# A change to a kernel

A Trainium2 kernel in raw Bass. Each change is traced through the code before it is run; then its result is given, and at the end why.

## The inputs

From the reference program:

~~~python
kernel_name = 'mk_adaln_d2_jaxref_r8_9ad184'
~~~

The reference program's inputs, by name, type and shape:

~~~text
L0_attn_x: float32 [8, 512, 128]
L0_ffn_shared_w1: float32 [512, 128]
L0_ffn_shared_b1: float32 [512]
L0_ffn_shared_w2: float32 [128, 512]
L0_ffn_shared_b2: float32 [128]
L0_ffn_router_w: float32 [8, 128]
L0_ffn_router_b: float32 [8]
L0_ffn_spec_w1: float32 [8, 512, 128]
L0_ffn_spec_b1: float32 [8, 512]
L0_ffn_spec_w2: float32 [8, 128, 512]
L0_ffn_spec_b2: float32 [8, 128]
L0_c: float32 [8, 128]
L0_wmod: float32 [128, 768]
L1_attn_W_qkv: float32 [16, 128, 24]
L1_attn_W_out: float32 [16, 8, 128]
L1_ffn_wf: float32 [128, 128]
L1_ffn_uf: float32 [128, 128]
L1_ffn_bf: float32 [128]
L1_ffn_wi: float32 [128, 128]
L1_ffn_ui: float32 [128, 128]
L1_ffn_bi: float32 [128]
L1_ffn_wc: float32 [128, 128]
L1_ffn_uc: float32 [128, 128]
L1_ffn_bc: float32 [128]
L1_ffn_wo: float32 [128, 128]
L1_ffn_uo: float32 [128, 128]
L1_ffn_bo: float32 [128]
L1_ffn_in_c: float32 [128]
L1_c: float32 [8, 128]
L1_wmod: float32 [128, 768]
~~~

## The kernel

This version passes the check below. Parts that the changes do not touch are left out, as marked.

~~~python
from contextlib import ExitStack
import numpy as np
import concourse.bass as bass
from concourse import mybir
F32 = mybir.dt.float32
F32R = mybir.dt.float32r
BF16 = mybir.dt.bfloat16
ALU = mybir.AluOpType
ACT = mybir.ActivationFunctionType
AX_X = mybir.AxisListType.X
P = 128
NB = 8
S = 512
D = 128
NT = S // P
NE = 9
NR = NE - 1
FF = 512
NC = FF // P
NU = NE * NC
VCH = (3,)
LAG = 3
RING = 6
NH = 16
HD = D // NH
LN_EPS = 1e-5
SIM_EPS = 1e-8
TINY = 1e-37
BIG = 1e30
NPART = 3
KROWS = NPART * NPART * HD
KMAX = KROWS + NPART
VW = 32
FG = 4
MAX_UNITS = [(0, (0, 1, 2, 3)), (1, (0, 1)), (1, (2, 3))] + [(t, (n,)) for t in (2, 3) for n in range(4)]
NM = NH // 4 * len(MAX_UNITS)
UNITS = [u for n in (0, 2) for u in (((n, 0, 0),), ((n, 1, 0), (n, 3, 3 * P)), ((n + 1, 0, 0),),
                                     ((n + 1, 1, 0), (n + 1, 3, 3 * P)), ((n, 2, 0), (n + 1, 2, 2 * P)))]
# ... lines 39 to 46 stand in the diff
A_TH, A_HT, A_COMB, A_RBC, A_EXP, A_OT = 5, 7, 10, 13, 19, 25
P_RSTD1, P_NORM, P_RSTD2 = 1, 8, 28
Y_AT = 8
def wait_low(eng, s, b, i):
    e, c = divmod(i, NC)
    mine = [j for j in range(NC) if (j in VCH) == (c in VCH)]
    eng.wait_ge(s["glv" if c in VCH else "gl"], NE * len(mine) * b + len(mine) * e + mine.index(c) + 1)
class Chain:
    def __init__(self, eng, sem, per, start=0):
        self.eng, self.sem, self.per, self.start = eng, sem, per, start
        self.base, self.n = start, 0
    def batch(self, b):
        assert self.n in (0, self.per), (self.n, self.per)
        self.base, self.n = self.start + b * self.per, 0
    def did(self, ins):
        ins.then_inc(self.sem, 1)
        self.n += 1
    def wait(self):
        self.eng.wait_ge(self.sem, self.base + self.n)
def layer0(nc, ins, X, modT, dram, out, stop):
    modrow_d, comb_d = dram("modrow_d", [NB, 4 * D]), dram("comb_d", [NR, S])
    with ExitStack() as ctx:
        def sb(name, shape, dt=F32):
            return ctx.enter_context(nc.sbuf_tensor(name, shape, dt))
        def sem(name):
            return ctx.enter_context(nc.semaphore("a_" + name))
        ident, ones, rank = sb("ident", [P, P]), sb("ones", [P, P]), sb("rank", [P, NR])
        w1h, w1l = sb("w1h", [P, NE, FF], F32R), sb("w1l", [P, NE, FF], F32R)
        w2h, w2l = sb("w2h", [P, NE, NC, D], F32R), sb("w2l", [P, NE, NC, D], F32R)
        b1, b2 = sb("b1", [P, NE, NC]), sb("b2", [P, NE])
        rw, rb = sb("rw", [P, NR]), sb("rb", [P, NR])
        cT, silu = sb("cT", [P, 2, NB]), sb("silu", [P, 2, NB])
        wmod = sb("wmod", [P, 2, 6, D])
        gmag = sb("gmag", [P, 2, NB])
        modrow, rmag = sb("modrow", [NB, 4, D]), sb("rmag", [NB, 2, D])
        BC = sb("BC", [P, NB, 4, D])
        half, eps, tiny = sb("half", [P, NT]), sb("eps", [P, NT]), sb("tiny", [P, NT])
        xs, x1 = sb("xs", [P, NT, D]), sb("x1", [P, NT, D])
        stats, mv, rstd = sb("stats", [P, NT, 6]), sb("mv", [P, NT, 2]), sb("rstd", [P, NT])
        n_tok, h_tok = sb("n_tok", [P, NT, D]), sb("h_tok", [P, NT, D])
        hT, rbc, oT = sb("hT", [P, S]), sb("rbc", [P, S]), sb("oT", [P, S])
# ... lines 88 to 104 left out
        PS = ctx.enter_context(nc.psum_tensor("PS", [P, 8, 512], F32))
        AUX = PS[:, 0, :]
# ... lines 107 to 123 left out
        def _(sp):
# ... lines 125 to 143 left out
            def share_weights(b):
# ... lines 145 to 147 left out
                if isinstance(b, int) and b == 0:
                    sp.wait_ge(s["wlo"], NE)
                for part, lo, hi in (("wb1", 0, 2), ("wb2", 2, NR)):
                    sp.dma_start(WB[:, lo:hi, :].rearrange("p e n -> p (e n)"),
                                 comb_d[lo:hi].rearrange("(o e) n -> o (e n)", o=1).broadcast_to([P, (hi - lo) * S])
                                 ).then_inc(s[part], 16)
# ... lines 154 to 166 left out
        def _(pool):
# ... lines 168 to 208 left out
            def pair(b, after=True):
                for i in range(NU):
                    low_part(b, i)
                    if after:
# ... lines 213 to 226 left out
        def _(act):
            act.wait_ge(s["early"], EARLY)
            act.activation(silu[:, :, :], cT[:, :, :], ACT.Tanh, scale=0.5).then_inc(s["tanhc"], 1)
            def copy_hT(b):
                act.wait_ge(s["hT_ps"], b + 1)
                act.copy(hT[:, :], AUX).then_inc(s["hT"], 1)
# ... lines 233 to 235 left out
            def copy_norms(b):
                act.wait_ge(s["rbc_ps"], b + 1)
                act.copy(rbc[:, :], AUX).then_inc(s["rbc"], 1)
# ... lines 239 to 242 left out
            def copy_oT(b):
                act.wait_ge(s["oT_ps"], b + 1)
                act.copy(oT[:, :], AUX).then_inc(s["oT"], 1)
# ... lines 246 to 251 left out
            def gelu(b, i):
                e, c = divmod(i, NC)
                act.wait_ge(s["mm1"], NU * b + i + 1)
                if not (isinstance(b, int) and b == 0 and i < RING):
# ... lines 256 to 270 left out
            def pair(b, after=True):
                for i in range(NU):
# ... lines 273 to 277 left out
                    if after:
# ... lines 279 to 291 left out
        def _(pe):
# ... lines 293 to 309 left out
            def dots(b, j):
# ... lines 311 to 313 left out
                if j == 0 and not (isinstance(b, int) and b == 0):
# ... lines 315 to 322 left out
            def attend(b, j):
                pe.wait_ge(s["E"], NT * b + j + 1)
                i = pe.matmul(AUX, h_tok[:, j, :], R[:, j, :], start=(j == 0), stop=(j == NT - 1))
# ... lines 326 to 347 left out
            def first_product(b, i):
# ... lines 349 to 351 left out
                if isinstance(b, int) and b == 0 and c == 0:
                    pe.wait_ge(s["wlo"], e + 1)
                if not (isinstance(b, int) and b == 0 and i < 3):
                    pe.wait_ge(s["g"], NU * b + i - 2)
                cols = slice(c * P, (c + 1) * P)
# ... lines 357 to 359 left out
            def second_product(b, i):
                e, c = divmod(i, NC)
                wait_low(pe, s, b, i)
                if c == 0 and not (isinstance(b, int) and b == 0 and e < 2):
# ... lines 364 to 378 left out
            def pair(b, before=True, after=True):
                for i in range(NU):
# ... lines 381 to 387 left out
                    if before and i == T_Z:
                        transpose_z(b - 1)
                    if after:
# ... lines 391 to 394 left out
                        if T_DOTS <= i < T_DOTS + NT:
                            if before and i == T_DOTS + 1:
# ... lines 397 to 408 left out
            pair(0, before=False)
            with pe.Fori(1, NB - 1) as b:
                pair(b)
            pair(NB - 1, after=False)
            transpose_z(NB - 1)
        @block.vector
        def _(dve):
# ... lines 416 to 449 left out
            def statistics(src):
                for t in range(NT):
                    dve.bn_stats(stats[:, t, :], src[:, t, :])
                dve.drain()
                for t in range(NT):
                    i = dve.bn_aggr(mv[:, t, :], stats[:, t, :])
                i.then_inc(s["stat"], 1)
# ... lines 457 to 463 left out
            def start_tokens(b):
                ch.batch(b)
                dve.wait_ge(s["x_in"], 16 * b + 16)
                statistics(xs)
# ... lines 468 to 487 left out
            def attention_out(b):
# ... lines 489 to 501 left out
                statistics(x1)
# ... lines 503 to 505 left out
            def second_modulation(b):
                dve.wait_ge(s["h2_ps"], b + 1)
                dve.tensor_scalar(h2T[:, :], AUX, modT[:, 0, 4, bass.ds(b, 1)], modT[:, 0, 3, bass.ds(b, 1)], ALU.mult,
                                  ALU.add).then_inc(s["h2T"], 1)
            def split_h2(b):
                dve.wait_ge(s["h2T"], b + 1)
                if not (isinstance(b, int) and b == 0):
# ... lines 513 to 553 left out
            def high_part(b, i):
                dve.wait_ge(s["g"], NU * b + i + 1)
                if not (isinstance(b, int) and b == 0 and i < RING):
# ... lines 557 to 562 left out
            def expert_out(b, e):
                dve.wait_ge(s["mm2"], NU * b + NC * (e + 1))
                if e == 0:
                    if not (isinstance(b, int) and b == 0):
# ... lines 567 to 592 left out
            def pair(b, before=True, after=True):
                for i in range(NU):
# ... lines 595 to 601 left out
                    if before and i == V_Z:
                        finish(b - 1)
                    if after:
# ... lines 605 to 624 left out
                if after:
                    split_h2(b + 1)
                expert_out(b, NE - 1)
            pair(0, before=False)
            with dve.Fori(1, NB - 1) as b:
                pair(b)
            pair(NB - 1, after=False)
            finish(NB - 1)
def layer1(nc, ins, out, X, modT, dram, stop):
    q_d, k_d = dram("q_d", [NPART, HD, NH, S], BF16), dram("k_d", [NPART, NPART, HD, NH, S], BF16)
    mx_d, o_d = dram("mx_d", [NPART, NH * S], BF16), dram("o_d", [2, P, S])
    with ExitStack() as ctx:
        def sb(name, shape, dt=F32):
            return ctx.enter_context(nc.sbuf_tensor(name, shape, dt))
        def sem(name):
            return ctx.enter_context(nc.semaphore("b_" + name))
        eye, one, maskf = sb("eye", [P, P]), sb("one", [P, 1]), sb("maskf", [P, 2, P])
        eye16, mask16, maskT16 = sb("eye16", [P, P], BF16), sb("mask16", [P, P], BF16), sb("maskT16", [P, P], BF16)
        ones16 = sb("ones16", [NPART, S], BF16)
        wq, wout = sb("wq", [P, 3, D]), sb("wout", [P, D])
        wsum, yscale = sb("wsum", [P, 1]), sb("yscale", [P, NB])
        gw, gbias, gbh = sb("gw", [P, 8, D]), sb("gbias", [P, 5]), sb("gbh", [P, 2])
        half, eps = sb("halfb", [P, NT]), sb("epsb", [P, NT])
        stat3, mv3, rstd3 = sb("stat3", [P, NT, 6]), sb("mv3", [P, NT, 2]), sb("rstd3", [P, NT])
        n3 = sb("n3", [P, NT, D])
        h3 = sb("h3", [P, S])
        qf, kf, left = sb("qf", [P, S]), sb("kf", [P, S]), sb("left", [P, S])
        q3, k3 = sb("q3", [P, NPART, S], BF16), sb("k3", [P, NPART, S], BF16)
        QST, KST = sb("QST", [KMAX, 2, NH, S], BF16), sb("KST", [KMAX, 2, NH, S], BF16)
        VA = sb("VA", [P, 2, NT, NH, VW])
        nm = sb("nm", [P, 2, NH, NT])
        nmT, nleft = sb("nmT", [NH * NT, P]), sb("nleft", [NH * NT, P])
        nm3 = sb("nm3", [NH * NT, NPART, P], BF16)
        W = sb("W", [P, 2, UG, S])
        OT = sb("OT", [P, 2, S])
        Z, rz, zT = sb("Z", [P, HD + 1, S // HD]), sb("rz", [P, S // HD]), sb("zT", [P, S])
        stat4, mv4, rstd4 = sb("stat4", [P, NT, 6]), sb("mv4", [P, NT, 2]), sb("rstd4", [P, NT])
        n4 = sb("n4", [P, NT, D])
        h4 = sb("h4", [P, S])
        gates, cst = sb("gates", [P, 3, S]), sb("cst", [P, S])
        keep, new = sb("keep", [P, S]), sb("new", [P, S])
        XO, cu = sb("XO", [P, NB, S]), sb("cu", [P, S])
        PS = ctx.enter_context(nc.psum_tensor("PB", [P, 8, S], F32))
# ... lines 668 to 674 stand in the diff
        block = ctx.enter_context(nc.Block())
        loads = [(eye[:, :], ins["ident"]), (wout[:, :], ins["wout"]),
                 (wq[:, :, :], ins["wq"]), (maskf[:, :, :], ins["mask"]), (gw[:, :, :], ins["gw"]),
                 (gbias[:, :], ins["gbias"])]
        LOADS = 16 * len(loads)
        def bodies(eng, body):
            body(0, 0, False, True, True)
            with eng.Fori(0, (NB - 4) // 2) as r:
                for k in range(2):
                    body(2 * r + k + 1, (k + 1) % 2, True, True, True)
            body(NB - 3, (NB - 3) % 2, True, True, True)
            body(NB - 2, (NB - 2) % 2, True, True, False)
            body(NB - 1, (NB - 1) % 2, True, False, False)
        @block.sync
        def _(sp):
            for dst, src in loads:
                sp.dma_start(dst, src).then_inc(s["loads"], 16)
            sp.wait_ge(s["const"], 1)
            for par in range(2):
                sp.dma_start(KST[KROWS:KMAX, par, :, :],
# ... lines 695 to 716 stand in the diff
                sp.wait_ge(s["mxd"], 16 * b + 16)
                sp.dma_start(QST[KROWS:KMAX, par, :, :].rearrange("p n q -> p (n q)"), mx_d).then_inc(s["mxs"], 16)
            def keep_out(b, bank):
                sp.wait_ge(s[f"po{bank}"], b + 1)
                sp.dma_start(o_d[bank], OT[:, bank, :]).then_inc(s[f"od{bank}"], 16)
            def reshape_out(b, bank):
                sp.wait_ge(s[f"od{bank}"], 16 * b + 16)
                for n in (range(0, 12), range(12, NH))[bank]:
# ... lines 725 to 743 stand in the diff
            with sp.Fori(0, NB // FG) as r:
                for k in range(FG):
                    sp.wait_ge(s["fin"], FG * r + k + 1)
                    sp.dma_start(out[FG * r + k].rearrange("(t p) d -> p t d", p=P),
                                 X[:, FG * r + k, :, :]).then_inc(s["store"], 16)
            sp.wait_ge(s["store"], 16 * NB)
        @block.gpsimd
        def _(pool):
            pool.memset(half[:, :], -0.5)
            pool.memset(eps[:, :], LN_EPS)
            pool.memset(one[:, :], 1.0)
            pool.memset(nm[:, :, :, :], 0.0)
            pool.memset(ones16[:, :], 1.0).then_inc(s["const"], 1)
            pool.memset(VA[:, :, :, :, :], 0.0).then_inc(s["zero"], 1)
            pool.wait_ge(s["zero"], 1)
            for j in range(4):
                c = (j % 3) * (HD + 1) + HD
                i = pool.memset(VA[:, :, :, 4 * j:4 * j + 4, c:c + 1].rearrange("p a k n o -> p (a k) (n o)"), 1.0)
            i.then_inc(s["zero"], 1)
            ch = Chain(pool, s["pool_b"], 1)
            ch4 = Chain(pool, s["dve_p"], 1)
            def inverse_root(ch, dst, src, ready):
                ch.did(pool.tensor_tensor(dst, src, eps[:, :], ALU.add))
                ch.wait()
                pool.tensor_tensor(dst, dst, half[:, :], ALU.pow).then_inc(ready, 1)
            def rstd_third(b):
                ch.batch(b)
                pool.wait_ge(s["st3"], b + 1)
                inverse_root(ch, rstd3[:, :], mv3[:, :, 1], s["rs3"])
            def rstd_fourth(b):
                ch4.batch(b)
                pool.wait_ge(s["st4"], b + 1)
                inverse_root(ch4, rstd4[:, :], mv4[:, :, 1], s["rs4"])
            pool.wait_ge(s["const"], 1)
# ... lines 778 to 787 stand in the diff
        def _(act):
            act.wait_ge(s["loads"], LOADS)
            def copy_q(b):
                act.wait_ge(s["q_ps"], b + 1)
                act.activation(qf[:, :], AUX, ACT.Copy, scale=float(HD) ** -0.5).then_inc(s["qf"], 1)
            def copy_k(b):
                act.wait_ge(s["k_ps"], b + 1)
                act.copy(kf[:, :], AUX).then_inc(s["kf"], 1)
            def exps(b, v):
                j = v // UG
                act.wait_ge(s["sT"], NV * b + v + 1)
                if v % UG == 0 and not (isinstance(b, int) and b == 0 and j < 2):
                    act.wait_ge(s["pv"], 4 * b + j - 1)
                act.activation(W[:, j % 2, v % UG, :], PS[:, 3 + v % 3, :], ACT.Exp).then_inc(s["w"], 1)
            def copy_out(b, bank):
                act.wait_ge(s["pv"], 4 * b + 3 + bank)
                act.copy(OT[:, bank, :], PS[:, OUT[bank], :]).then_inc(s[f"po{bank}"], 1)
            def gate(b, k):
                act.wait_ge(s["g_ps"], 4 * b + k + 1)
                if k == 3:
                    act.activation(XO[:, b, :], AUX, ACT.Identity, bias=gbias[:, 3:4]).then_inc(s["xo"], 1)
                    return
                act.activation(gates[:, k, :], AUX, ACT.Tanh, bias=gbh[:, k:k + 1] if k < 2 else gbias[:, 2:3],
                               scale=0.5 if k < 2 else 1.0).then_inc(s["gate"], 1)
            for b in range(2):
                copy_q(b)
                copy_k(b)
            def body(b, par, before, after, ahead):
                for v in range(NV):
                    exps(b, v)
                    if before and v in GATES:
                        gate(b - 1, GATES.index(v))
                    if ahead and v == C_Q:
                        copy_q(b + 2)
                    if ahead and v == C_K:
                        copy_k(b + 2)
                    if v == C_OUT:
                        copy_out(b, 0)
                copy_out(b, 1)
            bodies(act, body)
            for k in range(4):
                gate(NB - 1, k)
            act.wait_ge(s["cu_ps"], 1)
            act.copy(cu[:, :], PS[:, 4, :]).then_inc(s["cu"], 1)
            with act.Fori(0, NB // FG) as r:
                for k in range(FG):
                    act.wait_ge(s["pre"], FG * r + k + 1)
                    act.activation(W[:, 0, k, :], W[:, 0, k, :], ACT.Tanh).then_inc(s["th"], 1)
        @block.tensor
        def _(pe):
            pe.wait_ge(s["loads"], LOADS)
            pe.wait_ge(s["const"], 1)
            pe.matmul(PS[:, 0, 0:1], wout[:, :], one[:, :], start=True, stop=True).then_inc(s["wsum"], 1)
            def tiles(v):
                return v[:, :].rearrange("p (t q) -> p t q", t=NT)
            def transposes(bank, src, ready):
                for t in range(NT):
                    i = pe.transpose(bank[:, t * P:(t + 1) * P], src[:, t, :], eye[:, :])
                i.then_inc(ready, 1)
# ... lines 847 to 853 stand in the diff
                pe.matmul(AUX, wq[:, 0, :], h3[:, :], start=True, stop=True).then_inc(s["q_ps"], 1)
            def project_k(b):
                pe.wait_ge(s["qf"], b + 1)
                pe.matmul(AUX, wq[:, 1, :], h3[:, :], start=True, stop=True).then_inc(s["k_ps"], 1)
            def project_v(b):
                if isinstance(b, int) and b == 0:
                    pe.wait_ge(s["kf"], 1)
                else:
                    pe.wait_ge(s["nmT"], b)
                for t in range(NT):
                    i = pe.matmul(AUX[:, t * P:(t + 1) * P], h3[:, t * P:(t + 1) * P], wq[:, 2, :], start=True, stop=True)
                i.then_inc(s["v_ps"], 1)
# ... lines 866 to 872 stand in the diff
                for i, n in enumerate(heads):
                    n += 4 * g4
                    c0 = i * cols
                    bank = PS[:, 1 + u % 2, :]
                    pe.matmul(bank[:, c0:c0 + cols], QST[0:KROWS, par, n, t * P:(t + 1) * P], KST[0:KROWS, par, n, 0:cols],
                              start=True, stop=False)
                    last = pe.matmul(bank[:, c0 + t * P:c0 + cols], eye16[:, :], mask16[:, :], start=False, stop=True)
                last.then_inc(s["sc"], 1)
            def transpose_maxima(b):
                pe.wait_ge(s["mx"], NM * b + NM)
                pe.transpose(PS[:, 0, 0:P], nm[:, :, :, :].rearrange("p a n t -> p (a n t)"), eye[:, :]).then_inc(s["nm_ps"], 1)
            def scores(b, par, v):
                if v == 0:
                    pe.wait_ge(s["mxs"], 16 * b + 16)
                    if not (isinstance(b, int) and b == 0):
                        pe.wait_ge(s["w"], NV * b)
                elif v >= 3:
                    pe.wait_ge(s["w"], NV * b + v - 2)
                for n, k, c0 in UNITS[v % UG]:
                    n += 4 * (v // UG)
                    bank, cols = PS[:, 3 + v % 3, :], (NT - k) * P
                    pe.matmul(bank[:, c0:c0 + cols], KST[:, par, n, k * P:(k + 1) * P], QST[:, par, n, k * P:S],
                              start=True, stop=False)
                    last = pe.matmul(bank[:, c0:c0 + P], eye16[:, :], maskT16[:, :], start=False, stop=True)
                last.then_inc(s["sT"], 1)
            def values(b, par, j):
                pe.wait_ge(s["w"], NV * b + UG * (j + 1))
                if j in (0, 3) and not (isinstance(b, int) and b == 0):
                    pe.wait_ge(s[f"po{j // 3}"], b)
                if j == 0:
                    pe.wait_ge(s["va"], b + 1)
                for k in range(NT):
                    for quad in range(4):
                        u, c0 = WHERE[quad, k]
                        last = pe.matmul(PS[32 * quad:32 * quad + 32, OUT[j // 3], k * P:S], VA[:, par, k, 4 * j + quad, :],
                                         W[:, j % 2, u, c0:c0 + (NT - k) * P], start=(k == 0 and j in (0, 3)),
                                         stop=(k == NT - 1 and j >= 2))
                last.then_inc(s["pv"], 1)
            def transpose_out(b):
                pe.wait_ge(s["zT"], b + 1)
                transposes(AUX, tiles(zT), s["x3_ps"])
            def transpose_fourth(b):
                pe.wait_ge(s["n4"], b + 1)
                transposes(AUX, n4, s["h4_ps"])
            def gate_sums(b, k):
                if k == 0:
                    pe.wait_ge(s["h4"], b + 1)
                    pe.wait_ge(s["c"], b + 1)
                else:
                    pe.wait_ge(s["gate"], 3 * b + k)
                i = pe.matmul(AUX, gw[:, 2 * k, :], h4[:, :], start=True, stop=(k == 3))
                if k < 3:
                    i = pe.matmul(AUX, gw[:, 2 * k + 1, :], cst[:, :], start=False, stop=True)
                i.then_inc(s["g_ps"], 1)
            pe.wait_ge(s["eyes"], 1)
            transpose_third(0)
            project_q(0)
            project_k(0)
            project_v(0)
            pe.wait_ge(s["onesrow"], 32)
            transpose_third(1)
            project_q(1)
            project_k(1)
            for u in range(NM):
                row_scores(0, 0, u)
            pe.wait_ge(s["kf"], 2)
            transpose_maxima(0)
            def body(b, par, before, after, ahead):
                for v in range(NV):
                    scores(b, par, v)
                    if v >= UG and (v - C_LAG) % UG == UG - 1:
# ... lines 944 to 967 stand in the diff
            transpose_fourth(NB - 1)
            for k in range(4):
                gate_sums(NB - 1, k)
            pe.wait_ge(s["c"], NB + 1)
            pe.matmul(PS[:, 4, :], gw[:, 7, :], cst[:, :], start=True, stop=True).then_inc(s["cu_ps"], 1)
            with pe.Fori(0, NB // FG) as r:
                for k in range(FG):
                    pe.wait_ge(s["hg"], FG * r + k + 1)
                    transposes(PS[:, k, :], W[:, 0, k, :].rearrange("p (t q) -> p t q", t=NT), s["f_ps"])
        @block.vector
        def _(dve):
            dve.wait_ge(s["loads"], LOADS)
            dve.tensor_copy(eye16[:, :], eye[:, :])
            dve.tensor_copy(mask16[:, :], maskf[:, 0, :])
            dve.tensor_copy(maskT16[:, :], maskf[:, 1, :])
            dve.tensor_scalar(gbh[:, :], gbias[:, 0:2], 0.5, None, ALU.mult).then_inc(s["eyes"], 1)
            dve.memset(cst[:, :], 0.0)
            dve.wait_ge(s["wsum"], 1)
            dve.tensor_copy(wsum[:, :], PS[:, 0, 0:1])
            dve.drain()
            dve.tensor_scalar(yscale[:, :], modT[:, 1, 2, :], wsum[:, 0:1], None, ALU.mult)
            dve.tensor_scalar(cst[:, :], cst[:, :], gbias[:, 4:5], None, ALU.add).then_inc(s["c"], 1)
            fr, mx = Chain(dve, s["dve_f"], 6), Chain(dve, s["dve_m"], 3)
            rec = Chain(dve, s["dve_t"], 3)
            def statistics(b, stats, mv, ready):
                for t in range(NT):
                    dve.bn_stats(stats[:, t, :], X[:, b, t, :])
                dve.drain()
                for t in range(NT):
                    i = dve.bn_aggr(mv[:, t, :], stats[:, t, :])
                i.then_inc(ready, 1)
            def normalize(b, dst, mv, rstd, ready):
                for t in range(NT):
                    i = dve.tensor_scalar(dst[:, t, :], X[:, b, t, :], mv[:, t, 0:1], rstd[:, t:t + 1],
                                          ALU.subtract, ALU.mult)
                i.then_inc(ready, 1)
            def split(ch, parts, src, left, ready):
                ch.did(dve.tensor_copy(parts[:, 0, :], src))
                ch.wait()
                ch.did(dve.tensor_tensor(left, src, parts[:, 0, :], ALU.subtract))
                ch.wait()
# ... lines 1009 to 1011 left out
            def normalize_third(b):
                dve.wait_ge(s["rs3"], b + 1)
                dve.wait_ge(s["st3"], b + 1)
                normalize(b, n3, mv3, rstd3, s["n3"])
            def modulate(b, dst, bank, k, come, ready):
                dve.wait_ge(come, b + 1)
                dve.tensor_scalar(dst[:, :], bank, modT[:, 1, k + 1, bass.ds(b, 1)], modT[:, 1, k, bass.ds(b, 1)],
                                  ALU.mult, ALU.add).then_inc(ready, 1)
            def split_q(b):
                fr.batch(b)
                dve.wait_ge(s["qf"], b + 1)
                if not (isinstance(b, int) and b == 0):
                    dve.wait_ge(s["qd"], 16 * b)
                split(fr, q3, qf[:, :], left[:, :], s["q3"])
            def split_k(b):
                dve.wait_ge(s["kf"], b + 1)
                if not (isinstance(b, int) and b == 0):
                    dve.wait_ge(s["kd"], 48 * b)
                dve.wait_ge(s["q3"], b + 1)
                split(fr, k3, kf[:, :], left[:, :], s["k3"])
            def place_values(b, par):
                dve.wait_ge(s["v_ps"], b + 1)
                v_ps = AUX.rearrange("p (k n h) -> p k n h", k=NT, h=HD)
                for j in range(4):
                    c = (j % 3) * (HD + 1)
                    i = dve.tensor_copy(VA[:, par, :, 4 * j:4 * j + 4, c:c + HD], v_ps[:, :, 4 * j:4 * j + 4, :])
                i.then_inc(s["va"], 1)
            def maxima(b, u):
                g4, (t, heads) = u // len(MAX_UNITS), MAX_UNITS[u % len(MAX_UNITS)]
                dve.wait_ge(s["sc"], NM * b + u + 1)
                n0, k, cols = 4 * g4 + heads[0], len(heads), (t + 1) * P
                dve.tensor_reduce(nm[:, 0, n0:n0 + k, t], PS[:, 1 + u % 2, 0:k * cols].rearrange("p (k q) -> p k q", k=k),
                                  AX_X, ALU.max, negate=True).then_inc(s["mx"], 1)
            def split_maxima(b):
                dve.wait_ge(s["nm_ps"], b + 1)
                dve.tensor_copy(nmT[:, :], PS[0:NH * NT, 0, 0:P]).then_inc(s["nmT"], 1)
                mx.batch(b)
                dve.wait_ge(s["nmT"], b + 1)
                split(mx, nm3, nmT[:, :], nleft[:, :], s["nm3"])
            def scale_out(b):
                dve.wait_ge(s["z"], 16 * NH * b + 16 * NH)
                dve.reciprocal(rz[:, :], Z[:, HD, :])
                dve.drain()
                dve.scalar_tensor_tensor(out=zT[:, :].rearrange("p (r h) -> p h r", h=HD), in0=Z[:, 0:HD, :],
                                         scalar=yscale[:, bass.ds(b, 1)],
                                         in1=rz[:, :].unsqueeze(1).broadcast_to([P, HD, S // HD]),
                                         op0=ALU.mult, op1=ALU.mult).then_inc(s["zT"], 1)
            def add_attention(b):
                dve.wait_ge(s["x3_ps"], b + 1)
                dve.tensor_tensor(X[:, b, :, :], X[:, b, :, :], AUX.rearrange("p (t d) -> p t d", t=NT),
                                  ALU.add).then_inc(s["x3"], 1)
                dve.drain()
                statistics(b, stat4, mv4, s["st4"])
            def normalize_fourth(b):
                dve.wait_ge(s["rs4"], b + 1)
                dve.wait_ge(s["st4"], b + 1)
                normalize(b, n4, mv4, rstd4, s["n4"])
            def recur(b):
                rec.batch(b)
                dve.wait_ge(s["gate"], 3 * b + 3)
                dve.wait_ge(s["g_ps"], 4 * b + 3)
                rec.did(dve.scalar_tensor_tensor(out=keep[:, :], in0=gates[:, 0, :], scalar=1.0, in1=cst[:, :], op0=ALU.add, op1=ALU.mult))
                rec.did(dve.scalar_tensor_tensor(out=new[:, :], in0=gates[:, 1, :], scalar=1.0, in1=gates[:, 2, :], op0=ALU.add, op1=ALU.mult))
                rec.wait()
                rec.did(dve.tensor_tensor(keep[:, :], keep[:, :], new[:, :], ALU.add))
# ... lines 1077 to 1083 stand in the diff
                split_k(b)
            statistics(0, stat3, mv3, s["st3"])
            normalize_third(0)
            project(0)
            dve.wait_ge(s["zero"], 2)
            place_values(0, 0)
            statistics(1, stat3, mv3, s["st3"])
            normalize_third(1)
            project(1)
            for u in range(NM):
# ... lines 1094 to 1113 stand in the diff
                        modulate(b + 2, h3, AUX, 0, s["h3_ps"], s["h3"])
                    if ahead and u == met(C_Q):
# ... lines 1116 to 1121 stand in the diff
            scale_out(NB - 1)
            add_attention(NB - 1)
            normalize_fourth(NB - 1)
            modulate(NB - 1, h4, AUX, 3, s["h4_ps"], s["h4"])
            recur(NB - 1)
            dve.wait_ge(s["cu"], 1)
            dve.wait_ge(s["xo"], NB)
            with dve.Fori(0, NB // FG) as r:
                for k in range(FG):
                    b = FG * r + k
                    dve.tensor_tensor(W[:, 0, k, :], XO[:, b, :], cu[:, :], ALU.add).then_inc(s["pre"], 1)
                for k in range(FG):
                    b = FG * r + k
                    dve.wait_ge(s["th"], b + 1)
                    dve.tensor_scalar(W[:, 0, k, :], W[:, 0, k, :], modT[:, 1, 5, bass.ds(b, 1)], None,
                                      ALU.mult).then_inc(s["hg"], 1)
                for k in range(FG):
                    b = FG * r + k
                    dve.wait_ge(s["f_ps"], b + 1)
                    dve.tensor_tensor(X[:, b, :, :], X[:, b, :, :], PS[:, k, :].rearrange("p (t d) -> p t d", t=NT),
                                      ALU.add).then_inc(s["fin"], 1)
def build(nc, ins, out, stop=None):
    with ExitStack() as ctx:
        X = ctx.enter_context(nc.sbuf_tensor("X", [P, NB, NT, D], F32))
        modT = ctx.enter_context(nc.sbuf_tensor("modT", [P, 2, 6, NB], F32))
        def dram(name, shape, dt=F32):
            return nc.dram_tensor(name, shape, dt, kind="Internal").ap()
        layer0(nc, ins, X, modT, dram, out, stop)
        if stop != "A":
            layer1(nc, ins, out, X, modT, dram, stop)
def host_layout(v):
    a = {k: np.asarray(x) for k, x in v.items()}
    w1 = np.concatenate([a["L0_ffn_shared_w1"][None], a["L0_ffn_spec_w1"]])
    w2 = np.concatenate([a["L0_ffn_shared_w2"][None], a["L0_ffn_spec_w2"]])
    b1 = np.concatenate([a["L0_ffn_shared_b1"][None], a["L0_ffn_spec_b1"]])
    b2 = np.concatenate([a["L0_ffn_shared_b2"][None], a["L0_ffn_spec_b2"]])
    wqkv = a["L1_attn_W_qkv"].reshape(NH, D, 3, HD)
    return {
        "x": a["L0_attn_x"],
        "cT": np.stack([a["L0_c"].T, a["L1_c"].T], 1),
        "wmod": np.stack([a["L0_wmod"], a["L1_wmod"]], 1).reshape(D, 2, 6, D),
# ... lines 1163 to 1168 left out
        "wq": np.stack([wqkv[:, :, 0].transpose(1, 2, 0).reshape(D, NH * HD), wqkv[:, :, 1].transpose(1, 2, 0).reshape(D, NH * HD),
                        wqkv[:, :, 2].transpose(1, 0, 2).reshape(D, NH * HD)], 1),
        "wout": a["L1_attn_W_out"].reshape(NH * HD, D),
        "gw": np.stack([a["L1_ffn_" + n].T for n in ("wf", "uf", "wi", "ui", "wc", "uc", "wo", "uo")], 1),
        "gbias": np.stack([a["L1_ffn_" + n] for n in ("bf", "bi", "bc", "bo", "in_c")], 1),
        "mask": np.stack([np.triu(np.full((P, P), -1e10, np.float32), 1), np.tril(np.full((P, P), -1e10, np.float32), -1)], 1),
# ... lines 1175 to 1191 left out
~~~

## The check

Each version is built for the chip and then run in the instruction-level simulator with its race detector on. The run must end, and the outputs must be finite and agree with the reference within bounds. A version can fail by a data race, a semaphore race, a deadlock, NaN or inf, wrong values, a read of memory that it has not written, or a refusal by the build. The simulator fills memory that was never written with NaN and refuses most reads of bytes that still belong to an earlier tile.

## Change 1, to the kernel above

~~~diff
--- before.py
+++ after.py
@@ -39,8 +39,11 @@
 WHERE = {(n, k): (u, c) for u, pieces in enumerate(UNITS) for n, k, c in pieces}
 UG = len(UNITS)
 NV = NH // 4 * UG
-C_LAG, C_V, C_X3, C_H4, C_G0, C_G1, C_G2, C_G3, C_MAX, C_H3, C_Q, C_K, C_NM, C_OUT = 2, 1, 8, 12, 14, 16, 18, 20, 11, 24, 26, 28, 33, 33
-D_ST3, D_N3, D_GAP = 4, 16, 3
+def issued(v):
+    return min(max(v - C_MAX + 1, 0) * NM // C_SPAN, NM)
+C_LAG, C_V, C_H3, C_Q, C_K, C_X3, C_H4, C_G0, C_G1, C_G2, C_G3, C_OUT, C_NM = 2, 1, 3, 5, 7, 13, 17, 19, 20, 22, 23, 33, 36
+C_MAX, C_SPAN = 1, 35
+D_N3, D_Z, D_N4, D_GAP = 1, 11, 18, 1
 T_ROUTER, T_H, T_Z, T_COMB, T_NORM, T_DOTS, T_ATT, T_O, T_N = 0, 6, 5, 9, 12, 13, 21, 26, 31
 V_START, V_ROUTE1, V_TOK, V_ROUTE2, V_ROUTE3, V_Z, V_DIAG, V_R, V_SIM, V_OUT, V_TOK2, V_MOD = (
     0, 1, 4, 3, 7, 6, 10, 14, 15, 26, 29, 32)
@@ -668,7 +671,7 @@
         AUX = PS[:, 0, :]
         OUT = (6, 7)
         GATES = (C_G0, C_G1, C_G2, C_G3)
-        names = ("loads wsum const eyes zero onesrow st3 rs3 n3 h3_ps h3 q_ps qf k_ps kf q3 k3 qd kd qst v_ps va sc mx nm_ps"
+        names = ("loads wsum const eyes zero onesrow st3 rs3 n3 h3_ps h3 q_ps qf k_ps kf q3 k3 qd kd qst0 qst1 v_ps va sc mx nm_ps"
                  " nmT nm3 mxd mxs sT w pv po0 po1 od0 od1 z zT x3_ps x3 st4 rs4 n4 h4_ps h4 g_ps gate xo c cu_ps cu pre th hg"
                  " f_ps fin store pool_b dve_p dve_f dve_m dve_t").split()
         s = {n: sem(n) for n in names}
@@ -695,22 +698,23 @@
                              ones16[:, :].unsqueeze(1).broadcast_to([NPART, NH, S])).then_inc(s["onesrow"], 16)
             def keep_parts(b):
                 if not (isinstance(b, int) and b == 0):
-                    sp.wait_ge(s["qst"], 64 * b)
+                    sp.wait_ge(s["qst1"], 64 * b)
                 sp.wait_ge(s["q3"], b + 1)
                 sp.dma_start(q_d.rearrange("s h n q -> (h n) s q"), q3[:, :, :]).then_inc(s["qd"], 16)
                 sp.wait_ge(s["k3"], b + 1)
                 for sq in range(NPART):
                     sp.dma_start(k_d[:, sq].rearrange("s h n q -> (h n) s q"), k3[:, :, :]).then_inc(s["kd"], 16)
-            def stack(b, par):
+            def stack(b, par, part):
+                heads = slice(part * NH // 2, (part + 1) * NH // 2)
                 if not (isinstance(b, int) and b < 2):
-                    sp.wait_ge(s["sT"], NV * (b - 1))
+                    sp.wait_ge(s["sT"], NV * (b - 2) + NV // 2 * (part + 1))
                 sp.wait_ge(s["qd"], 16 * b + 16)
                 for sk in range(NPART):
-                    sp.dma_start(QST[sk * NPART * HD:(sk + 1) * NPART * HD, par, :, :].rearrange("p n q -> p (n q)"),
-                                 q_d.rearrange("s h n q -> (s h) (n q)")).then_inc(s["qst"], 16)
+                    sp.dma_start(QST[sk * NPART * HD:(sk + 1) * NPART * HD, par, heads, :],
+                                 q_d[:, :, heads, :].rearrange("s h n q -> (s h) n q")).then_inc(s[f"qst{part}"], 16)
                 sp.wait_ge(s["kd"], 48 * b + 48)
-                sp.dma_start(KST[0:KROWS, par, :, :].rearrange("p n q -> p (n q)"),
-                             k_d.rearrange("k s h n q -> (k s h) (n q)")).then_inc(s["qst"], 16)
+                sp.dma_start(KST[0:KROWS, par, heads, :],
+                             k_d[:, :, :, heads, :].rearrange("k s h n q -> (k s h) n q")).then_inc(s[f"qst{part}"], 16)
             def share_maxima(b, par):
                 sp.wait_ge(s["nm3"], b + 1)
                 sp.dma_start(mx_d.rearrange("s (k q) -> k s q", q=P), nm3[:, :, :]).then_inc(s["mxd"], 16)
@@ -725,19 +729,23 @@
                     row = 32 * (n % 4) + (n // 4 % 3) * (HD + 1)
                     sp.dma_start(Z[n * HD:(n + 1) * HD, :, :],
                                  o_d[bank, row:row + HD + 1, :].rearrange("c (a r) -> a c r", a=HD)).then_inc(s["z"], 16)
-            keep_parts(0)
-            stack(0, 0)
-            keep_parts(1)
+            for b in range(2):
+                keep_parts(b)
+                if b == 1:
+                    sp.wait_ge(s["sc"], NM // 2 + 1)
+                for part in range(2):
+                    stack(b, b, part)
             share_maxima(0, 0)
             def body(b, par, before, after, ahead):
-                if after:
-                    stack(b + 1, 1 - par)
                 if ahead:
                     keep_parts(b + 2)
+                    stack(b + 2, par, 0)
                 keep_out(b, 0)
                 if after:
                     share_maxima(b + 1, 1 - par)
                 reshape_out(b, 0)
+                if ahead:
+                    stack(b + 2, par, 1)
                 keep_out(b, 1)
                 reshape_out(b, 1)
             bodies(sp, body)
@@ -778,10 +786,10 @@
             rstd_third(0)
             rstd_third(1)
             def body(b, par, before, after, ahead):
+                if ahead:
+                    rstd_third(b + 2)
                 if before:
                     rstd_fourth(b - 1)
-                if ahead:
-                    rstd_third(b + 2)
             bodies(pool, body)
             rstd_fourth(NB - 1)
         @block.scalar
@@ -847,7 +855,7 @@
             def transpose_third(b):
                 pe.wait_ge(s["n3"], b + 1)
                 if not (isinstance(b, int) and b == 0):
-                    pe.wait_ge(s["xo"], b - 2) if not (isinstance(b, int) and b <= 2) else pe.wait_ge(s["va"], 1)
+                    pe.wait_ge(s["va"], b)
                 transposes(AUX, n3, s["h3_ps"])
             def project_q(b):
                 pe.wait_ge(s["h3"], b + 1)
@@ -866,7 +874,9 @@
             def row_scores(b, par, u):
                 g4, (t, heads) = u // len(MAX_UNITS), MAX_UNITS[u % len(MAX_UNITS)]
                 if u == 0:
-                    pe.wait_ge(s["qst"], 64 * b + 64)
+                    pe.wait_ge(s["qst0"], 64 * b + 64)
+                if u == NM // 2:
+                    pe.wait_ge(s["qst1"], 64 * b + 64)
                 if u >= 2:
                     pe.wait_ge(s["mx"], NM * b + u - 1)
                 cols = (t + 1) * P
@@ -944,24 +954,25 @@
                         values(b, par, (v - C_LAG) // UG)
                     if after and v == C_V:
                         project_v(b + 1)
-                    if before and v == C_X3:
-                        transpose_out(b - 1)
-                    if before and v == C_H4:
-                        transpose_fourth(b - 1)
-                    if before and v in GATES:
-                        gate_sums(b - 1, GATES.index(v))
-                    if after and C_MAX <= v < C_MAX + NM // 2:
-                        for u in range(2 * (v - C_MAX), 2 * (v - C_MAX) + 2):
-                            row_scores(b + 1, 1 - par, u)
-                    if after and v == C_NM:
-                        pe.wait_ge(s["kf"], b + 3) if ahead else pe.wait_ge(s["xo"], b)
-                        transpose_maxima(b + 1)
                     if ahead and v == C_H3:
                         transpose_third(b + 2)
                     if ahead and v == C_Q:
                         project_q(b + 2)
                     if ahead and v == C_K:
                         project_k(b + 2)
+                    if before and v == C_X3:
+                        pe.wait_ge(s["kf"], b + 3) if ahead else pe.wait_ge(s["va"], NB)
+                        transpose_out(b - 1)
+                    if before and v == C_H4:
+                        transpose_fourth(b - 1)
+                    if before and v in GATES:
+                        gate_sums(b - 1, GATES.index(v))
+                    if after:
+                        for u in range(issued(v - 1), issued(v)):
+                            row_scores(b + 1, 1 - par, u)
+                    if after and v == C_NM:
+                        pe.wait_ge(s["xo"], b) if before else pe.wait_ge(s["kf"], 3)
+                        transpose_maxima(b + 1)
                 values(b, par, 3)
             bodies(pe, body)
             transpose_out(NB - 1)
@@ -1077,7 +1088,7 @@
                 rec.wait()
                 dve.tensor_scalar(cst[:, :], keep[:, :], 0.5, None, ALU.mult).then_inc(s["c"], 1)
             def met(v):
-                return min(2 * (v - C_MAX) + D_GAP, NM - 1)
+                return min(issued(v) - 1 + D_GAP, NM - 1)
             def project(b):
                 modulate(b, h3, AUX, 0, s["h3_ps"], s["h3"])
                 split_q(b)
@@ -1094,20 +1105,13 @@
                 maxima(0, u)
             split_maxima(0)
             def body(b, par, before, after, ahead):
-                if after:
-                    place_values(b + 1, 1 - par)
-                if before:
-                    scale_out(b - 1)
-                    add_attention(b - 1)
-                    normalize_fourth(b - 1)
-                    modulate(b - 1, h4, AUX, 3, s["h4_ps"], s["h4"])
+                if ahead:
+                    statistics(b + 2, stat3, mv3, s["st3"])
                 for u in range(NM):
                     if after:
                         maxima(b + 1, u)
-                    if before and u == met(C_G2):
-                        recur(b - 1)
-                    if ahead and u == D_ST3:
-                        statistics(b + 2, stat3, mv3, s["st3"])
+                    if after and u == met(C_V):
+                        place_values(b + 1, 1 - par)
                     if ahead and u == D_N3:
                         normalize_third(b + 2)
                     if ahead and u == met(C_H3):
@@ -1116,6 +1120,16 @@
                         split_q(b + 2)
                     if ahead and u == met(C_K):
                         split_k(b + 2)
+                    if before and u == D_Z:
+                        scale_out(b - 1)
+                    if before and u == met(C_X3):
+                        add_attention(b - 1)
+                    if before and u == D_N4:
+                        normalize_fourth(b - 1)
+                    if before and u == met(C_H4):
+                        modulate(b - 1, h4, AUX, 3, s["h4_ps"], s["h4"])
+                    if before and u == met(C_G2):
+                        recur(b - 1)
                 if after:
                     split_maxima(b + 1)
             bodies(dve, body)
~~~

### Trace

1. Hunks in order.
- Constants: `issued(v)` added; C_MAX=1, C_SPAN=35, new slots, D_Z and D_N4 new, D_ST3 removed.
- Names: `qst` becomes `qst0` and `qst1`.
- SP: `keep_parts` waits `qst1`; `stack` is halved by heads with a new `sT` threshold; the prologue and body are reordered and a wait on `sc` is added.
- Pool: `rstd_third` moves ahead of `rstd_fourth`.
- PE: `transpose_third` waits `va`; `row_scores` waits `qst0` and `qst1`; AUX (bank 0) work is reordered.
- DVE: `met` is changed; statistics come first; `place_values`, `scale_out` and the fourth-norm steps move into the u loop.

2. Numbers. UG=10, NV=40, NM=4*11=44. `issued(v)` = min(44v//35, 44): v=1..8 gives 1,2,3,5,6,7,8,10; v=13:16, 17:21, 18:22, 19:23, 22:27, 23:28, 34:42, 35:44. `issued(-1)`=0. All 44 units are issued by v=35, before C_NM=36. `met`: C_V 1, C_H3 3, C_Q 6, C_K 8, C_X3 16, C_H4 21, C_G2 27. Every added DVE branch has u below 44.

3. Does PE wait for DVE work placed behind a later row score? `transpose_third` (v=3) needs `n3` and `va`, both after maxima 1; row 1 goes out at v=2. `project_q` (v=5) needs `h3` after maxima 3; row 3 goes out at v=4. `transpose_out` (v=13) needs `zT` after maxima 11; row 11 goes out at v=10 (issued(9)=11). `transpose_fourth` (v=17) needs `n4` after maxima 18; row 18 goes out at v=16 (issued(16)=20). Gate 0 (v=19) needs `h4` after maxima 21; row 21 goes out at v=18. Recur follows maxima 27, whose row follows gate 3 at v=23. No cycle appears.

4. ACT. Copies at v=5 and v=7, and gates at 19, 20, 22, 23, follow `exps(v)`, while PE issues them after `scores(v)`. Gate 1 on PE at v=20 needs ACT gate 0 after exps 19, whose `sT` is already issued. This holds.

5. Overwrites of AUX. `project_v(b+1)` waits `nmT` b+1. `transpose_third(b+2)` waits `va` b+2, so `place_values(b+1)` has read. `project_k` waits `qf`. At C_X3, `kf` b+3 covers the k copy; in body 6 `va`>=8 covers the values. In body 7 `zT`>=7 comes from DVE after `split_maxima(7)`, which waited for `nmT`. The fourth transpose follows `n4`, after `add_attention`. `transpose_maxima(b+1)` waits `xo` b, or `kf` 3 in body 0. Each AUX reader is covered.

6. Other reused buffers. `h3(b+2)` is written after `h3_ps`, behind `project_v(b+1)` on PE. `VA[1-par]` is written after `v_ps`, behind `values(b-1,3)`. `Z` is rewritten after `po0` b+1, which ACT reaches at v=33, past the gates of b-1 and so past `scale_out(b-1)`. `mv3` is rewritten only after normalize of b+1, which waited `rs3`. Pool meets st3 for b+2 and then st4 for b-1, as DVE produces them.

7. Does `stack(b+2, par, 0)` overwrite live heads? It waits `sT`>=40b+20; scores v<20 use heads 0..7, exactly the slice 0:8. Part 1 waits 40b+40. Row scores of b finished in body b-1. The operands are 24 and 72 partitions in dim 0, with (s h) and (k s h) uniform in stride, so the access patterns are legal.

8. SP liveness. Body b needs `q3` and `k3` (DVE u=6, u=8), then `sT`, then `po0` at v=33, `nm3` after v=36, and `sT` 40b+40. Row u=22 at v=19 needs `qst1` of b+1, issued in body b-1. `D_Z` needs `z` of b-1, also issued there. The prologue wait `sc`>=23 needs only `stack(0)` and `project(1)`, which precede it. No deadlock.

9. Semaphore ambiguity. `qst0` for b+2 increments only after `sT` 40b+20, past PE's wait on `qst0` at v=1. `qst1` for b+2 comes after all scores of b, past v=19. For b=1 the wait `sc`>=23 puts `stack(1)` behind PE's waits for both 64s. These counts are unambiguous.

10. Who orders the rewrite of `q_d` and `k_d` after the part 0 reads? Previously `wait_ge(s["qst"], 64 * b)` covered all four DMAs. Now `wait_ge(s["qst1"], 64 * b)` covers only heads 8..15, while `keep_parts` rewrites all heads. In steady state `keep_parts(b+2)` also waits `q3`>=b+3. `split_q(b+2)` follows maxima(b+1,6), whose row scores followed PE's wait on `qst0`>=64(b+2). That indirect path closes bodies 0 to 5.

11. The prologue lacks that path. SP issues `stack(0,0,0)` (three reads of `q_d`, one of `k_d`, onto `qst0`), then part 1 onto `qst1`, then `keep_parts(1)`: `qst1`>=64, `q3`>=2, write `q_d`; `k3`>=2, write `k_d`. On DVE `project(1)` precedes `maxima(0, u)`. On PE `project_q(1)` and `project_k(1)` precede `row_scores(0,0,0)`, the first wait on `qst0`. SP's `sc` wait stands after `keep_parts(1)`. So no semaphore carries completion of the part 0 reads to the writes of `q_d[..., 0:8, :]` and of `k_d`.

12. Does queue order help? The Trainium skill's DMA page states that completion is not FIFO per issuing engine and asks for the earlier DMA's semaphore. Part 1 probably runs on the same SDMA engines (24 and 72 both divide by 12), and its late completion makes a stale value improbable. That is an inference from shape rather than a recorded ordering. A detector that credits one queue with order would accept it.

13. Weighing. Liveness, AUX reuse, head slices and counts all close. The one open place is the DRAM overwrite in `keep_parts(1)` against `stack(0,0,0)`, which only unstated queue order could cover. The forecast is a data race on `q_d`, with `k_d` next. A pass remains quite possible if the detector takes `qst1` completion to cover the earlier DMAs of the same queue.

Verdict before the run: it fails with a data race (chance of passing: 48 in 100).

### Result

The version passed the check.

## Why change 1 passed

A near version failed with a semaphore race:

~~~text
SemaphoreRace: SP (I-3449) increments semaphore 179:b_qst0 from 64 to 80 and is not ordered after PE (I-4791)'s wait for it >= 64, which can be met by SP (I-3430) (incremented it to 16), SP (I-3431) (incremented it to 32), SP (I-3432) (incremented it to 48), SP (I-3434) (incremented it to 64) and also by SP (I-3431) (incremented it to 32), SP (I-3432) (incremented it to 48), SP (I-3434) (incremented it to 64) and this update: on hardware the wait may pass after either.
~~~

From that version to this one:

~~~diff
--- before.py
+++ after.py
@@ -732,4 +732,6 @@
             for b in range(2):
                 keep_parts(b)
+                if b == 1:
+                    sp.wait_ge(s["sc"], NM // 2 + 1)
                 for part in range(2):
                     stack(b, b, part)
@@ -785,8 +787,8 @@
             rstd_third(1)
             def body(b, par, before, after, ahead):
+                if ahead:
+                    rstd_third(b + 2)
                 if before:
                     rstd_fourth(b - 1)
-                if ahead:
-                    rstd_third(b + 2)
             bodies(pool, body)
             rstd_fourth(NB - 1)
~~~

The easiest place to break is the prologue. `stack(0, 0, 0)` raises `qst0` to 64, and `stack(1, 1, 0)` raises it again. PE first waits for `qst0` >= 64 at `row_scores(0, 0, 0)`, after `project_k(1)`. In the near version nothing held the second stack behind that wait, or behind all four increments that it counts. The message shows it: SP (I-3449) takes `b_qst0` from 64 to 80, so PE (I-4791)'s wait could be met without I-3430, the first of four loads.

The added `sp.wait_ge(s["sc"], NM // 2 + 1)` closes this. NM is 44, so it waits for 23. The 23rd `sc` increment comes from u = 22, which PE issues after its waits on `qst0` (u = 0) and `qst1` (u = 22). Both halves of `stack(1, 1, part)` therefore follow PE's waits.

The deciding rule is in the message. The Trainium skill's page on DMA bandwidth and descriptors agrees: increments of a later DMA in flight on one semaphore can fill an earlier DMA's count.

In the bodies the `sT` thresholds do this work. `stack(b + 2, par, 0)` follows score v = 19, while PE's `qst0` wait is at v = 1. Part 1 follows v = 39, while the `qst1` wait is at v = 19.

On a chip. No chip run of this version is shown, and a pass in the simulator leaves that open.

The trace in hindsight. Steps 11 to 13 went wrong. Step 11 said that no semaphore carries the part 0 reads to `keep_parts(1)`, and step 12 called the shared engines "an inference from shape rather than a recorded ordering". Within one queue of one DMA engine a later packet's write comes after an earlier packet's read, and the same DMA page gives HWDGE the lowest-numbered k engines. With 24 or 72 as the slowest dim on both sides, k is 12 in both halves. Full completion on `qst1`, at 64, thus comes after the reads of `q_d` and `k_d` by the part 0 copies issued earlier on those engines, though it does not order their increments. The page's example is a later DMA on fewer engines. That the simulator accepts the order for this reason is likely; the run shows only that it reported nothing.

The second fault named, on `k_d`, falls with the same argument. Step 9 had already closed the real risk correctly.

To carry over. When one DMA semaphore is split by part, check that each prologue reuse is ordered after the consumer's wait on the earlier count, or after the increments that this wait counts. Before calling an earlier same-queue DMA's reads uncovered, work out k for both: on each engine they share, the later packet's write comes after the earlier packet's read, but not after its write.
